# Decoder layer: self-attention, linear cross-attention and routed experts

A Trainium2 kernel in raw Bass, and a series of changes to it. Each change is traced through the code, then its result is given.

The batch of 16 is handled as 8 pairs. `walk` runs `attention(0)` and then `iteration(j)`, in which eight steps `u` interleave the cross-attention tiles of pair `j`, the closing stages of pair `j - 1` and the self-attention of pair `j + 1`. Each engine issues its own instruction stream: PE multiplies into the PSUM tensors `pa`, `pf`, `pk` and `px`, act and dve evacuate them and compute the softmaxes and norms, gpsimd normalises and forms the low halves of split operands, and sync loads. All SBUF and PSUM tensors are fixed buffers, so counted semaphores (`then_inc` against `wait_ge`) order writers and readers. A second block then routes the tokens and runs the experts.

## The inputs

The reference program's inputs, by name, type and shape:

~~~text
x: float32 [16, 64, 512]
ctx_4096: float32 [16, 64, 512]
L0_attn_Wq: float32 [512, 512]
L0_attn_Wk: float32 [512, 128]
L0_attn_Wv: float32 [512, 128]
L0_attn_Wo: float32 [512, 512]
L0_xattn_Wq: float32 [512, 64]
L0_xattn_Wkv: float32 [1024, 64]
L0_xattn_Wout: float32 [64, 512]
L0_xattn_b_out: float32 [64]
L0_xattn_g: float32 [1, 64, 1]
L0_ffn_gate_w: float32 [16, 512]
L0_ffn_bias: float32 [16]
L0_ffn_Wg: float32 [16, 256, 512]
L0_ffn_Wu: float32 [16, 256, 512]
L0_ffn_Wd: float32 [16, 512, 256]
L0_ffn_Sg: float32 [256, 512]
L0_ffn_Su: float32 [256, 512]
L0_ffn_Sd: float32 [512, 256]
~~~

## The kernel

This version passes the check below. Parts that the changes do not touch are left out, as marked.

~~~python
from contextlib import ExitStack
import concourse.bass as bass
import concourse.mybir as mybir
import numpy as np
F32, F16, BF16 = mybir.dt.float32, mybir.dt.float16, mybir.dt.bfloat16
ALU = mybir.AluOpType
ACT = mybir.ActivationFunctionType
AX = mybir.AxisListType
B, S, H = 16, 64, 512
PAIRS = B // 2
HC = H // 128
NHQ, NHKV, D = 32, 8, 16
REP = NHQ // NHKV
NKV = NHKV * D
XH, XD = 8, 64
E, TOPK, I = 16, 4, 256
EPS = 1e-5
WS = 64.0
NEG = -1e30
WEXP = 2 * I * HC + H * I // 128
ZS = 16.0
def due(count):
    return not isinstance(count, int) or count > 0
def decoder_layer(nc, d):
    ctx = ExitStack()
    with ctx:
        def sb(name, shape, dt=F32):
            return ctx.enter_context(nc.sbuf_tensor(name, shape, dt))
        pairs_stack = ExitStack()
        def sb_pairs(name, shape, dt=F32):
            return pairs_stack.enter_context(nc.sbuf_tensor(name, shape, dt))
        def sem(name):
            return ctx.enter_context(nc.semaphore(name))
# ... lines 34 to 116 left out
        pa = ctx.enter_context(nc.psum_tensor("pa", [128, 1536], F32))
        pf = ctx.enter_context(nc.psum_tensor("pf", [128, 512], F32))
        pk = ctx.enter_context(nc.psum_tensor("pk", [128, 1024], F32))
        px = ctx.enter_context(nc.psum_tensor("px", [128, 1024], F32))
# ... lines 121 to 128 left out
        s_amax, s_asub, s_aexp, s_asum, s_arec = (sem(n) for n in ("s_amax", "s_asub", "s_aexp", "s_asum", "s_arec"))
        s_anorm, s_pt, s_pts, s_pv, s_ot, s_wo = (sem(n) for n in ("s_anorm", "s_pt", "s_pts", "s_pv", "s_ot", "s_wo"))
        s_ln1, s_rs1 = sem("s_ln1"), sem("s_rs1")
        s_ch, s_cl, s_x1h, s_x1l = (sem(n) for n in ("s_ch", "s_cl", "s_x1h", "s_x1l"))
        s_kmm, s_kmax, s_kneg, s_kexp, s_ktr, s_kts = (sem(n) for n in ("s_kmm", "s_kmax", "s_kneg", "s_kexp", "s_ktr", "s_kts"))
        s_kx, s_kxs, s_m, s_krec, s_mts = (sem(n) for n in ("s_kx", "s_kxs", "s_m", "s_krec", "s_mts"))
        s_qmm, s_qmax, s_qsub, s_qexp, s_qsum, s_qrec = (sem(n) for n in ("s_qmm", "s_qmax", "s_qsub", "s_qexp", "s_qsum", "s_qrec"))
        s_qnorm, s_qtr, s_xq = (sem(n) for n in ("s_qnorm", "s_qtr", "s_xq"))
        s_fin, s_oc, s_osq, s_var, s_vln, s_rst = (sem(n) for n in ("s_fin", "s_oc", "s_osq", "s_var", "s_vln", "s_rst"))
        s_ln2, s_rs2, s_x2st, s_x2t, s_xfh, s_xfl, s_gate, s_score = (
# ... lines 139 to 144 left out
        SETA, SETV = 5, 15
        def walk(eng, attention, iteration):
            attention(0)
            iteration(0, True, True, False)
            iteration(1, True, True, True)
            with eng.Fori(2, PAIRS - 1) as j:
                iteration(j, True, True, True)
            iteration(PAIRS - 1, False, True, True)
            iteration(PAIRS, False, False, True)
        def q_tile(j, u, lag):
            v = u - 2 - lag
            return (j, v) if v >= 0 else (j - 1, v + 8)
        def q_runs(j, u, lag, keys, prev):
            return keys if u - 2 - lag >= 0 else prev
        CONSTS = [("ident", ident), ("rope", rope), ("kmask", kmask), ("mask_q", mask_q_in), ("mask_k", mask_k_in),
                  ("onesbd", onesbd)]
        RAW = [("wqkv", w_in), ("wo", wo), ("xw", xw_in), ("wv", wv_in), ("wout", wout_in), ("xvec", xvec),
               ("gw", gw_in), ("gbias", gbias), ("before", before)]
        with nc.Block() as block:
            @block.sync
            def _(sp):
# ... lines 166 to 172 left out
                def load_k(j):
                    if due(2 * j):
                        sp.wait_ge(s_cl, 2 * j)
                    sp.dma_start(ctx_st[:], d["ctx"][bass.ds(j, 1)].rearrange("o p h -> (o p) h")).then_inc(s_ld_c, 16)
                    if due(j):
                        sp.wait_ge(s_kx, j)
                    sp.dma_start(ctxt_st[:], d["ctxt"][bass.ds(j, 1)].rearrange("o p c t -> (o p) c t")).then_inc(s_ld_ct, 16)
                def iteration(j, attend, keys, prev):
                    if attend:
                        load_a(j + 1)
                        load_k(j + 1)
# ... lines 184 to 193 left out
            def _(pe):
                def qkv(j):
# ... lines 196 to 202 left out
                    for lo, n in ((0, 512), (512, 256)):
                        for i, (x, w) in enumerate(parts):
                            for c in range(HC):
                                mm = pe.matmul(pa[:, lo:lo + n], x[:, c, :], w[:, c, lo:lo + n],
                                               start=(i == 0 and c == 0), stop=(i == 2 and c == HC - 1))
                    mm.then_inc(s_qkv, 1)
                def turn_qk(j):
# ... lines 210 to 228 left out
                PT_BANK = [1024, 0, 512, 1024]
                def turn_prob(j, t):
                    b, half = t // 2, t % 2
                    pe.wait_ge(s_anorm, 2 * j + b + 1)
                    if t == 1:
                        pe.wait_ge(s_asub, 2 * j + 2)
# ... lines 235 to 252 left out
                def out_proj(j):
                    pe.wait_ge(s_ot, j + 1)
                    for r in range(REP):
                        mm = pe.matmul(pa[:, 512:1024], o_t[:, r].rearrange("p b q -> p (b q)"), wo[:, r, :],
                                       start=(r == 0), stop=(r == REP - 1))
                    mm.then_inc(s_wo, 1)
# ... lines 259 to 267 left out
                def k_product(j, u):
                    b, dt = u // 4, u % 4
                    if dt == 0:
                        pe.wait_ge(s_cl, 2 * j + b + 1)
                    if due(8 * j + u):
                        pe.wait_ge(s_kexp, 8 * j + u)
# ... lines 274 to 300 left out
                def q_product(j, u):
                    b, nt = u // 4, u % 4
                    if nt == 0:
                        pe.wait_ge(s_x1l, 2 * j + b + 1)
                    if due(8 * j + u):
                        pe.wait_ge(s_qsub, 8 * j + u)
# ... lines 307 to 309 left out
                def q_turn(j, u):
                    pe.wait_ge(s_qnorm, 8 * j + u + 1)
                    if due(8 * j + u):
                        pe.wait_ge(s_xq, 8 * j + u)
# ... lines 314 to 324 left out
                def variance(j):
                    pe.wait_ge(s_osq, j + 1)
                    pe.matmul(pf[:], onesbd[:], osq[:], start=True, stop=True).then_inc(s_var, 1)
                def turn_x2(j):
                    pe.wait_ge(s_ln2, 4 * j + 4)
                    pe.wait_ge(s_vln, j + 1)
                    for c in range(HC):
                        mm = pe.transpose(pf[:, 128 * c:128 * c + 128], x2_st[:, 128 * c:128 * c + 128], ident[:])
                    mm.then_inc(s_x2t, 1)
                def gate(j):
                    pe.wait_ge(s_xfl, j + 1)
                    pe.wait_ge(s_xfh, j + 1)
                    parts = [(xf_h, gw_h), (xf_h, gw_l), (xf_l, gw_h), (xf_l, gw_l)]
                    for i, (x, w) in enumerate(parts):
                        for c in range(HC):
                            mm = pe.matmul(pf[:, 0:E], x[:, bass.ds(j, 1), c, :].rearrange("p o t -> p (o t)"), w[:, c, :],
                                           start=(i == 0 and c == 0), stop=(i == 3 and c == HC - 1))
                    mm.then_inc(s_gate, 1)
                def iteration(j, attend, keys, prev):
                    for u in range(8):
                        qj, qu = q_tile(j, u, 0)
                        tj, tu = q_tile(j, u, 1)
                        if keys:
                            k_product(j, u)
                        if q_runs(j, u, 0, keys, prev):
                            q_product(qj, qu)
                        if prev:
                            if u == 0:
                                k_contract(j - 1)
                            if u == 3:
                                final(j - 1)
                            if u == 5:
                                turn_x2(j - 1)
                            if u == 6:
                                gate(j - 1)
                        if attend:
                            if u == 5:
                                turn_prob(j + 1, 0)
                                turn_prob(j + 1, 1)
                            if u == 6:
                                turn_prob(j + 1, 2)
                                turn_prob(j + 1, 3)
                            if u == 7:
                                weigh_values(j + 1)
                        if keys:
                            k_turn(j, u)
                        if q_runs(j, u, 1, keys, prev):
                            q_turn(tj, tu)
                        if prev:
                            if u == 1:
                                k_matrix(j - 1)
                            if u == 3:
                                variance(j - 1)
                        if attend:
                            if u == 0:
                                qkv(j + 1)
                            if u == 1:
                                turn_qk(j + 1)
                            if u == 2:
                                scores(j + 1, 0)
                            if u == 3:
                                scores(j + 1, 1)
                            if u == 7:
                                out_proj(j + 1)
# ... lines 389 to 399 left out
            def _(act):
                def split_x(j):
                    act.wait_ge(s_ld_xt, 16 * (j + 1))
                    if due(j):
                        act.wait_ge(s_qkv, j)
                    act.activation(xt_h[:], xt_st[:], ACT.Copy).then_inc(s_xh, 1)
# ... lines 406 to 414 left out
                def q_out(j):
                    act.wait_ge(s_qkt, j + 1)
                    if due(2 * j):
                        act.wait_ge(s_sc, 2 * j)
                    act.activation(q_t[:].rearrange("p b r q -> p r b q"),
                                   pa[:, 1024:1536].rearrange("p (r b q) -> p r b q", r=REP, b=2), ACT.Copy).then_inc(s_qts, 1)
                def a_exp(j, b):
                    act.wait_ge(s_asub, 2 * j + b + 1)
                    act.activation(prob[:, b], prob[:, b], ACT.Exp, scale=D ** -0.5).then_inc(s_aexp, 1)
                PT_BANK = [1024, 0, 512, 1024]
                def prob_out(j, t):
                    b, half = t // 2, t % 2
                    act.wait_ge(s_pt, 4 * j + t + 1)
                    if t == 0:
                        if due(j):
                            act.wait_ge(s_pv, j)
                    act.activation(prob_t[:, b, 2 * half:2 * half + 2, :].rearrange("p g c -> p (g c)"),
                                   pa[:, PT_BANK[t]:PT_BANK[t] + 512], ACT.Copy).then_inc(s_pts, 1)
                def o_out(j):
                    act.wait_ge(s_pv, j + 1)
                    if due(j):
                        act.wait_ge(s_wo, j)
                    act.activation(o_t[:].rearrange("p r b q -> p b r q"),
                                   pa[:, 0:512].rearrange("p (b r q) -> p b r q", r=REP, b=2), ACT.Copy).then_inc(s_ot, 1)
                def root1(j):
                    act.wait_ge(s_ln1, 4 * j + 3)
                    act.activation(ln1[:], mv1[:, 1:2], ACT.Ln, bias=eps[:]).then_inc(s_rs1, 1)
                    act.wait_ge(s_rs1, 2 * j + 1)
                    act.activation(rstd1[:], ln1[:], ACT.Exp, scale=-0.5).then_inc(s_rs1, 1)
                def split_c(j, b):
                    act.wait_ge(s_ld_c, 16 * (j + 1))
                    if due(8 * j - 4 + 4 * b):
                        act.wait_ge(s_kmm, 8 * j - 4 + 4 * b)
                    act.activation(cs[64 * b:64 * b + 64, b, :], ctx_st[64 * b:64 * b + 64, :], ACT.Copy).then_inc(s_ch, 1)
                def split_x1(j, b):
                    act.wait_ge(s_ln1, 4 * j + 4)
                    if due(8 * j - 4 + 4 * b):
                        act.wait_ge(s_qmm, 8 * j - 4 + 4 * b)
                    act.activation(xs[64 * b:64 * b + 64, b, :],
                                   xres[64 * b:64 * b + 64, bass.ds(j, 1), :].rearrange("p o h -> p (o h)"),
                                   ACT.Copy).then_inc(s_x1h, 1)
                def k_exp(j, u):
                    b, dt = u // 4, u % 4
                    act.wait_ge(s_kmax, 8 * j + u + 1)
                    if due(8 * j + u - 1):
                        act.wait_ge(s_ktr, 8 * j + u - 1)
                    if u == 0:
                        if due(j):
                            act.wait_ge(s_krec, j)
                    act.activation(k_e[:, u % 2, :], pk[:, 0:512], ACT.Exp, bias=kmx[:, u:u + 1], scale=-1.0,
                                   accum_out=ksum[:, dt, b:b + 1]).then_inc(s_kexp, 1)
                def k_out(j, u):
                    b, dt = u // 4, u % 4
                    act.wait_ge(s_ktr, 8 * j + u + 1)
                    if u == 0:
                        if due(j):
                            act.wait_ge(s_kx, j)
                    act.activation(k_t[:, b, :, 128 * dt:128 * dt + 128],
                                   pk[:, 512:1024].rearrange("p (t c) -> p t c", t=4), ACT.Copy).then_inc(s_kts, 1)
                def kx_out(j):
                    act.wait_ge(s_kx, j + 1)
                    if due(j):
                        act.wait_ge(s_m, j)
                    act.activation(kx[:], pf[:], ACT.Copy).then_inc(s_kxs, 1)
                def q_exp(j, u):
                    act.wait_ge(s_qsub, 8 * j + u + 1)
                    act.activation(q_e[:, u % 2, :], q_e[:, u % 2, :], ACT.Exp, scale=1 / WS).then_inc(s_qexp, 1)
# ... lines 482 to 489 left out
                def centre(j):
                    act.wait_ge(s_fin, j + 1)
                    if due(4 * j - 3):
                        act.wait_ge(s_ln2, 4 * j - 3)
                    act.activation(oc[:], pf[:], ACT.Identity, bias=bc[:]).then_inc(s_oc, 1)
                    act.wait_ge(s_oc, j + 1)
                    act.activation(osq[:], oc[:], ACT.Square).then_inc(s_osq, 1)
                def root_o(j):
                    act.wait_ge(s_var, j + 1)
                    act.activation(ort[:], pf[:], ACT.Ln, bias=eps[:]).then_inc(s_vln, 1)
                    act.wait_ge(s_vln, j + 1)
                    act.activation(ort[:], ort[:], ACT.Exp, scale=-0.5).then_inc(s_rst, 1)
                def root2(j):
                    act.wait_ge(s_ln2, 4 * j + 3)
                    act.activation(ln2[:], mv2[:, 1:2], ACT.Ln, bias=eps[:]).then_inc(s_rs2, 1)
                    act.wait_ge(s_rs2, 2 * j + 1)
                    act.activation(rstd2[:], ln2[:], ACT.Exp, scale=-0.5).then_inc(s_rs2, 1)
                def x2t_hi(j):
                    act.wait_ge(s_x2t, j + 1)
                    act.activation(xf_h[:, bass.ds(j, 1)].rearrange("p o c t -> p (o c t)"), pf[:], ACT.Copy).then_inc(s_xfh, 1)
                def score_out(j):
                    act.wait_ge(s_gate, j + 1)
                    act.activation(score[:, bass.ds(j, 1), :].rearrange("p o e -> p (o e)"), pf[:, 0:E], ACT.Exp,
                                   scale=-1 / WS).then_inc(s_score, 1)
                def attention(j):
                    split_x(j)
                    values(j)
                    q_out(j)
                    a_exp(j, 0)
                    a_exp(j, 1)
                    for t in range(4):
                        prob_out(j, t)
                    o_out(j)
                    split_c(j, 0)
                    split_c(j, 1)
                    root1(j)
                    split_x1(j, 0)
                    split_x1(j, 1)
                def iteration(j, attend, keys, prev):
                    for u in range(8):
                        qj, qu = q_tile(j, u, 0)
                        tj, tu = q_tile(j, u, 2)
                        if attend and u == 0:
                            split_x(j + 1)
                        if prev and keys and u == 0:
                            root1(j)
                        if q_runs(j, u, 2, keys, prev):
                            q_tout(tj, tu)
                        if keys:
                            k_exp(j, u)
                        if prev:
                            if u == 1:
                                kx_out(j - 1)
                            if u == 4:
                                root_o(j - 1)
                        if q_runs(j, u, 0, keys, prev):
                            q_exp(qj, qu)
                        if keys and prev and u == 1:
                            split_x1(j, 0)
                        if keys:
                            k_out(j, u)
                        if keys and prev and u == 0:
                            split_c(j, 1)
                        if keys and prev and u == 2:
                            split_x1(j, 1)
                        if prev:
                            if u == 3:
                                centre(j - 1)
                            if u == 4:
                                root2(j - 1)
                            if u == 5:
                                x2t_hi(j - 1)
                            if u == 6:
                                score_out(j - 1)
                        if attend:
                            if u == 1:
                                values(j + 1)
                            if u == 2:
                                q_out(j + 1)
                            if u in (3, 4):
                                a_exp(j + 1, u - 3)
                            if u == 5:
                                prob_out(j + 1, 0)
                                prob_out(j + 1, 1)
                            if u == 6:
                                prob_out(j + 1, 2)
                                prob_out(j + 1, 3)
                                split_c(j + 1, 0)
                            if u == 7:
                                o_out(j + 1)
                act.preload_act_table_set("natural_log_exp_and_others")
                act.wait_ge(s_wraw, 16 * len(RAW))
                for lo in range(0, HC, 2):
                    act.activation(wqkv_h[:, lo:lo + 2, :], w_in[:, lo:lo + 2, :], ACT.Copy, scale=WS).then_inc(s_seta, 1)
                act.activation(xwq_h[:], xw_in[:, 0, :], ACT.Copy, scale=WS).then_inc(s_seta, 1)
                act.activation(xwk_h[:], xw_in[:, 1, :], ACT.Copy, scale=-1.0).then_inc(s_seta, 1)
                act.activation(gw_h[:], gw_in[:], ACT.Copy, scale=WS).then_inc(s_seta, 1)
                act.wait_ge(s_setv, SETV)
                walk(act, attention, iteration)
            @block.vector
            def _(dve):
                def rotate(j):
                    dve.wait_ge(s_qkv, j + 1)
                    if due(j):
                        dve.wait_ge(s_qkt, j)
                    qk = pa[:, 0:H + NKV].rearrange("p (a b c) -> p a b c", b=2, c=8)
                    n = NHQ + NHKV
                    dve.tensor_tensor(qk_cos[:].rearrange("p a b c -> p a (b c)"), qk.rearrange("p a b c -> p a (b c)"),
                                      rope[:, 0, :].unsqueeze(1).to_broadcast([128, n, 16]), ALU.mult).then_inc(s_rope, 1)
                    for half in range(2):
                        dve.tensor_tensor(qk_sin[:, :, half, :], qk[:, :, 1 - half, :],
                                          rope[:, 1, 8 * half:8 * half + 8].unsqueeze(1).to_broadcast([128, n, 8]),
                                          ALU.mult).then_inc(s_rope, 1)
                    dve.wait_ge(s_rope, 4 * j + 3)
                    dve.tensor_tensor(qk_cos[:], qk_cos[:], qk_sin[:], ALU.add).then_inc(s_rope, 1)
                def key_blocks(j):
                    dve.wait_ge(s_qkt, j + 1)
                    if due(2 * j):
                        dve.wait_ge(s_sc, 2 * j)
                    dve.tensor_tensor(kbd[:],
                                      pa[:, 768:896].rearrange("p (b m) -> p b m", b=2).unsqueeze(2).to_broadcast([128, 2, NHKV, S]),
                                      kmask[:].unsqueeze(1).unsqueeze(3).to_broadcast([128, 2, NHKV, S]), ALU.mult).then_inc(s_kbd, 1)
                def a_softmax(j, b):
                    sc = pa[:, 0:1024].rearrange("p (g m) -> p g m", m=S)
                    dve.wait_ge(s_sc, 2 * j + b + 1)
                    dve.tensor_reduce(amax[:, b, :], sc, AX.X, ALU.max).then_inc(s_amax, 1)
                    dve.wait_ge(s_amax, 2 * j + b + 1)
                    if due(4 * j - 2 + 2 * b):
                        dve.wait_ge(s_pt, 4 * j - 2 + 2 * b)
                    dve.tensor_tensor(prob[:, b], sc, amax[:, b, :].unsqueeze(2).to_broadcast([128, 16, S]),
                                      ALU.subtract).then_inc(s_asub, 1)
                def a_total(j, b):
                    dve.wait_ge(s_aexp, 2 * j + b + 1)
                    dve.tensor_reduce(asum[:, b, :], prob[:, b], AX.X, ALU.add).then_inc(s_asum, 1)
                    dve.wait_ge(s_asum, 2 * j + b + 1)
                    if due(2 * j - 1 + b):
                        dve.wait_ge(s_anorm, 2 * j - 1 + b)
                    dve.reciprocal(arec[:, b, :], asum[:, b, :]).then_inc(s_arec, 1)
                def norm1_stats(j):
                    dve.wait_ge(s_wo, j + 1)
                    dve.wait_ge(s_ld_x, 16 * (j + 1))
                    dve.tensor_tensor(y1[:], pa[:, 512:1024], x_st[:], ALU.add).then_inc(s_ln1, 1)
                    dve.wait_ge(s_ln1, 4 * j + 1)
                    dve.bn_stats(st1[:], y1[:]).then_inc(s_ln1, 1)
                    dve.wait_ge(s_ln1, 4 * j + 2)
                    dve.memset(pause[:], 0.0)
                    dve.bn_aggr(mv1[:], st1[:]).then_inc(s_ln1, 1)
                def norm1(j):
                    dve.wait_ge(s_rs1, 2 * j + 2)
                    dve.tensor_scalar(xres[:, bass.ds(j, 1), :].rearrange("p o h -> p (o h)"), y1[:], mv1[:, 0:1], rstd1[:],
                                      ALU.subtract, ALU.mult).then_inc(s_ln1, 1)
                def k_max(j, u):
                    dve.wait_ge(s_kmm, 8 * j + u + 1)
                    if due(8 * j - 7 + u):
                        dve.wait_ge(s_kexp, 8 * j - 7 + u)
                    dve.tensor_reduce(kmx[:, u:u + 1], pk[:, 0:512], AX.X, ALU.min).then_inc(s_kmax, 1)
                def q_max(j, u):
                    q = px[:, 0:512].rearrange("p (h d) -> p h d", d=XD)
                    dve.wait_ge(s_qmm, 8 * j + u + 1)
                    dve.tensor_reduce(qmx[:, u, :], q, AX.X, ALU.max).then_inc(s_qmax, 1)
                    dve.wait_ge(s_qmax, 8 * j + u + 1)
                    if due(8 * j + u - 1):
                        dve.wait_ge(s_qtr, 8 * j + u - 1)
                    dve.tensor_tensor(q_e[:, u % 2, :].rearrange("p (h d) -> p h d", d=XD), q,
                                      qmx[:, u, :].unsqueeze(2).to_broadcast([128, XH, XD]), ALU.subtract).then_inc(s_qsub, 1)
                def q_total(j, u):
                    dve.wait_ge(s_qexp, 8 * j + u + 1)
                    dve.tensor_reduce(qsum[:, u, :], q_e[:, u % 2, :].rearrange("p (h d) -> p h d", d=XD), AX.X,
                                      ALU.add).then_inc(s_qsum, 1)
                    dve.wait_ge(s_qsum, 8 * j + u + 1)
                    if due(8 * j - 7 + u):
                        dve.wait_ge(s_qnorm, 8 * j - 7 + u)
                    dve.reciprocal(qrec[:, u, :], qsum[:, u, :]).then_inc(s_qrec, 1)
                def k_sums(j):
                    dve.wait_ge(s_kexp, 8 * j + 8)
                    if due(j):
                        dve.wait_ge(s_mts, j)
                    dve.reciprocal(krec[:], ksum[:]).then_inc(s_krec, 1)
                def m_out(j):
                    dve.wait_ge(s_m, j + 1)
                    dve.wait_ge(s_krec, j + 1)
                    if due(j):
                        dve.wait_ge(s_fin, j)
                    dve.scalar_tensor_tensor(m_t[:].rearrange("p t b o -> p (t b) o"),
                                             pf[:].rearrange("p (g o) -> p g o", o=XD), XD ** -0.5,
                                             krec[:].rearrange("p t b -> p (t b)").unsqueeze(2).to_broadcast([128, 8, XD]),
                                             ALU.mult, ALU.mult).then_inc(s_mts, 1)
                def norm2_stats(j):
                    dve.wait_ge(s_rst, j + 1)
                    dve.scalar_tensor_tensor(y2[:], oc[:], xvec[:, 1:2], ort[:], ALU.mult, ALU.mult).then_inc(s_ln2, 1)
                    dve.wait_ge(s_ln2, 4 * j + 1)
                    dve.tensor_tensor(y2[:], y2[:], xres[:, bass.ds(j, 1), :].rearrange("p o h -> p (o h)"),
                                      ALU.add).then_inc(s_y2, 1)
                    dve.wait_ge(s_y2, j + 1)
                    dve.bn_stats(st2[:], y2[:]).then_inc(s_ln2, 1)
                    dve.wait_ge(s_ln2, 4 * j + 2)
                    dve.memset(pause[:], 0.0)
                    dve.bn_aggr(mv2[:], st2[:]).then_inc(s_ln2, 1)
                def norm2(j):
                    dve.wait_ge(s_rs2, 2 * j + 2)
                    if due(j):
                        dve.wait_ge(s_x2st, j)
                    dve.tensor_scalar(x2_st[:], y2[:], mv2[:, 0:1], rstd2[:], ALU.subtract, ALU.mult).then_inc(s_ln2, 1)
                def x2t_lo(j):
                    dve.wait_ge(s_xfh, j + 1)
                    dve.tensor_tensor(xf_l[:, bass.ds(j, 1)].rearrange("p o c t -> p (o c t)"), pf[:],
                                      xf_h[:, bass.ds(j, 1)].rearrange("p o c t -> p (o c t)"), ALU.subtract).then_inc(s_xfl, 1)
                def attention(j):
                    rotate(j)
                    key_blocks(j)
                    for b in range(2):
                        a_softmax(j, b)
                    for b in range(2):
                        a_total(j, b)
                    norm1_stats(j)
                    norm1(j)
                def iteration(j, attend, keys, prev):
                    for u in range(8):
                        qj, qu = q_tile(j, u, 0)
                        tj, tu = q_tile(j, u, 1)
                        if u == 0 and prev:
                            k_sums(j - 1)
                        if keys:
                            k_max(j, u)
                        if q_runs(j, u, 0, keys, prev):
                            q_max(qj, qu)
                        if keys and prev and u == 0:
                            norm1_stats(j)
                        if prev:
                            if u == 2:
                                m_out(j - 1)
                            if u == 5:
                                norm2(j - 1)
                            if u == 6:
                                x2t_lo(j - 1)
                        if q_runs(j, u, 1, keys, prev):
                            q_total(tj, tu)
                        if keys and prev and u == 0:
                            norm1(j)
                        if attend:
                            if u == 1:
                                rotate(j + 1)
                            if u == 2:
                                key_blocks(j + 1)
                            if u == 3:
                                a_softmax(j + 1, 0)
                            if u == 4:
                                a_total(j + 1, 0)
                                a_softmax(j + 1, 1)
                            if u == 5:
                                a_total(j + 1, 1)
                        if prev and u == 4:
                            norm2_stats(j - 1)
                dve.memset(vbd[:], 0.0).then_inc(s_setv, 1)
                dve.memset(pbd[:], 0.0).then_inc(s_setv, 1)
                dve.memset(eps[:], EPS).then_inc(s_setv, 1)
                dve.wait_ge(s_wraw, 16 * len(RAW))
                dve.wait_ge(s_const, 16 * len(CONSTS))
                dve.wait_ge(s_seta, SETA)
                for raw, hi, lo in ((w_in[:], wqkv_h[:], wqkv_l[:]), (xw_in[:, 0, :], xwq_h[:], xwq_l[:]),
                                    (gw_in[:], gw_h[:], gw_l[:])):
                    dve.scalar_tensor_tensor(lo, raw, WS, hi, ALU.mult, ALU.subtract).then_inc(s_setv, 1)
                dve.scalar_tensor_tensor(xwk_l[:], xw_in[:, 1, :], -1.0, xwk_h[:], ALU.mult, ALU.subtract).then_inc(s_setv, 1)
                dve.tensor_reduce(bmean[:], xvec[:, 2:2 + XD], AX.X, ALU.add).then_inc(s_setv, 1)
                dve.wait_ge(s_setp, 1)
                dve.tensor_reduce(pmean[:], pf[:].rearrange("p (h o) -> p h o", o=XD), AX.X, ALU.add).then_inc(s_setv, 1)
                dve.wait_ge(s_setv, 9)
                dve.scalar_tensor_tensor(bc[:], bmean[:], -1 / XD, xvec[:, 0:1], ALU.mult, ALU.add).then_inc(s_setv, 1)
                dve.tensor_scalar(pmean[:], pmean[:], 1 / XD, None, ALU.mult).then_inc(s_setv, 1)
                dve.wait_ge(s_setv, 11)
                for b in range(2):
                    rows = slice(64 * b, 64 * b + 64)
                    dve.tensor_tensor(pbd[rows, :, b, :], pf[rows, :].rearrange("p (h o) -> p h o", o=XD),
                                      pmean[rows, :].unsqueeze(2).to_broadcast([64, XH, XD]), ALU.subtract).then_inc(s_setv, 1)
                dve.tensor_copy(mask_q[:], mask_q_in).then_inc(s_setv, 1)
                dve.tensor_copy(mask_k[:], mask_k_in).then_inc(s_setv, 1)
                walk(dve, attention, iteration)
            @block.gpsimd
            def _(pool):
                def a_norm(j, b):
                    pool.wait_ge(s_arec, 2 * j + b + 1)
                    pool.tensor_tensor(prob[:, b], prob[:, b], arec[:, b, :].unsqueeze(2).to_broadcast([128, 16, S]),
                                       ALU.mult).then_inc(s_anorm, 1)
                def q_norm(j, u):
                    pool.wait_ge(s_qrec, 8 * j + u + 1)
                    q = q_e[:, u % 2, :].rearrange("p (h d) -> p h d", d=XD)
                    pool.tensor_tensor(q, q, qrec[:, u, :].unsqueeze(2).to_broadcast([128, XH, XD]),
                                       ALU.mult).then_inc(s_qnorm, 1)
                def keep_x2(j):
                    pool.wait_ge(s_ln2, 4 * j + 4)
                    pool.wait_ge(s_x2t, j + 1)
                    pool.tensor_copy(xres[:, bass.ds(j, 1), :].rearrange("p o h -> p (o h)"), x2_st[:]).then_inc(s_x2st, 1)
                def split_x(j):
                    pool.wait_ge(s_ld_xt, 16 * (j + 1))
                    pool.wait_ge(s_xh, j + 1)
                    if due(j):
                        pool.wait_ge(s_qkv, j)
                    pool.tensor_tensor(xt_l[:], xt_st[:], xt_h[:], ALU.subtract).then_inc(s_xl, 1)
                def split_c(j, b):
                    pool.wait_ge(s_ch, 2 * j + b + 1)
                    if due(8 * j - 4 + 4 * b):
                        pool.wait_ge(s_kmm, 8 * j - 4 + 4 * b)
                    pool.tensor_tensor(cs[64 - 64 * b:128 - 64 * b, b, :], ctx_st[64 * b:64 * b + 64, :],
                                       cs[64 * b:64 * b + 64, b, :], ALU.subtract).then_inc(s_cl, 1)
                def split_x1(j, b):
                    pool.wait_ge(s_x1h, 2 * j + b + 1)
                    if due(8 * j - 4 + 4 * b):
                        pool.wait_ge(s_qmm, 8 * j - 4 + 4 * b)
                    pool.tensor_tensor(xs[64 - 64 * b:128 - 64 * b, b, :],
                                       xres[64 * b:64 * b + 64, bass.ds(j, 1), :].rearrange("p o h -> p (o h)"),
                                       xs[64 * b:64 * b + 64, b, :], ALU.subtract).then_inc(s_x1l, 1)
                def attention(j):
                    split_x(j)
                    a_norm(j, 0)
                    a_norm(j, 1)
                    pool.wait_ge(s_anorm, 2 * j + 2)
                    split_c(j, 0)
                    pool.wait_ge(s_cl, 2 * j + 1)
                    split_c(j, 1)
                    pool.wait_ge(s_cl, 2 * j + 2)
                    split_x1(j, 0)
                    pool.wait_ge(s_x1l, 2 * j + 1)
                    split_x1(j, 1)
                    pool.wait_ge(s_x1l, 2 * j + 2)
                def iteration(j, attend, keys, prev):
                    for u in range(8):
                        tj, tu = q_tile(j, u, 1)
                        if attend and u == 0:
                            split_x(j + 1)
                        if keys and prev:
                            if u == 1:
                                pool.wait_ge(s_cl, 2 * j + 2)
                            if u in (2, 3):
                                if due(2 * j + u - 1):
                                    pool.wait_ge(s_x1l, 2 * j + u - 1)
                        if attend and u == 7:
                            pool.wait_ge(s_cl, 2 * j + 3)
                        if q_runs(j, u, 1, keys, prev):
                            q_norm(tj, tu)
                        if keys and prev:
                            if u < 3:
                                if due(8 * j + u - 2):
                                    pool.wait_ge(s_qnorm, 8 * j + u - 2)
                            if u == 0:
                                split_c(j, 1)
                            if u in (1, 2):
                                split_x1(j, u - 1)
                        if attend:
                            if u in (4, 5):
                                a_norm(j + 1, u - 4)
                            if u == 6:
                                if due(8 * j + u - 2):
                                    pool.wait_ge(s_qnorm, 8 * j + u - 2)
                                split_c(j + 1, 0)
                        if prev and u == 5:
                            keep_x2(j - 1)
                walk(pool, attention, iteration)
        pairs_stack.close()
        w_h = sb("w_h", [128, 2, WEXP], F16)
        w_l = sb("w_l", [128, 2, WEXP], F16)
        sg = sb("sg", [128, 2, I])
        z = sb("z", [128, 2, I])
        z_h = sb("z_h", [128, 2, 128], F16)
        z_l = sb("z_l", [128, 2, 128], F16)
        sig = sb("sig", [128, PAIRS, E])
        rank = sb("rank", [128, PAIRS, E])
        total = sb("total", [128, PAIRS])
        st3 = sb("st3", [128, PAIRS, 6])
        mv3 = sb("mv3", [128, PAIRS, 2])
        ln3 = sb("ln3", [128, PAIRS, 1])
        rstd3 = sb("rstd3", [128, PAIRS, 1])
        y3 = sb("y3", [128, 2, H])
        cmp_gt = sb("cmp_gt", [128, PAIRS, E, E])
        cmp_eq = sb("cmp_eq", [128, PAIRS, E, E])
        def experts(eng, one):
            for par in range(2):
                one(par, par, 0)
            with eng.Fori(1, E // 2) as p:
                for par in range(2):
                    one(2 * p + par, par, p)
            one(E, 0, E // 2)
        with nc.Block() as block:
            @block.sync
            def _(sp):
                def one(e, par, p):
                    if due(e - 1):
                        sp.wait_ge(s_wlo, e - 1)
                    sp.dma_start(w_raw[:, par], d["wexp"][bass.ds(e, 1)].rearrange("o p c -> (o p) c")).then_inc(s_ldw[par], 16)
                experts(sp, one)
# ... lines 879 to 884 left out
            def _(pe):
                def one(e, par, p):
                    pe.wait_ge(s_whi, e + 1)
                    pe.wait_ge(s_wlo, e + 1)
                    for i in range(PAIRS + 1):
                        if i < PAIRS:
                            if due(8 * e + i - 1):
                                pe.wait_ge(s_z, 8 * e + i - 1)
                            for n, (x, w) in enumerate(((xf_h, w_h), (xf_h, w_l), (xf_l, w_h))):
                                for c in range(HC):
                                    mm = pe.matmul(pgu[:, i % 2, :], x[:, i, c, :], w[:, par, 512 * c:512 * c + 512],
                                                   start=(n == 0 and c == 0), stop=(n == 2 and c == HC - 1))
                            mm.then_inc(s_gu, 1)
                        if i >= 1:
# ... lines 899 to 908 left out
                            for n, (x, w) in enumerate(((z_h, w_h), (z_h, w_l), (z_l, w_h))):
                                for c in range(2):
                                    mm = pe.matmul(py[:, t % 2, :], x[:, c, :], w[:, par, 2048 + 512 * c:2560 + 512 * c],
                                                   start=(n == 0 and c == 0), stop=(n == 2 and c == 1))
                            mm.then_inc(s_y, 1)
                experts(pe, one)
# ... lines 915 to 942 left out
                def step(ins):
                    nonlocal steps
                    ins.then_inc(s_route, 1)
                    steps += 1
                    dve.wait_ge(s_route, steps)
                def by_expert(a):
                    return a.unsqueeze(2).to_broadcast([128, PAIRS, E, E])
# ... lines 950 to 1003 left out
def layouts(i):
# ... lines 1005 to 1019 left out
    mask_q = np.tile(np.eye(S, dtype=np.float32), (1, 2))
# ... lines 1021 to 1041 left out
def kernel(**inputs):
# ... lines 1043 to 1046 left out
    d = {n[:-5]: nc.dram_tensor(n, a.shape, mybir.dt.from_np(a.dtype), kind="ExternalInput").ap() for n, a in arrays.items()}
    d["out"] = nc.dram_tensor("out_dram", (PAIRS, 128, H), F32, kind="ExternalOutput").ap()
# ... lines 1049 to 1052 left out
~~~

## The check

Each version is built for the chip and then run in the instruction-level simulator with its race detector on. The run must end, and the outputs must be finite and agree with the reference within bounds. A version can fail by a data race (a PSUM bank conflict among them), a semaphore race, a deadlock, NaN or inf, wrong values, a read of memory that it has not written, or a refusal by the build. The simulator fills memory that was never written with NaN and refuses most reads of bytes that still belong to an earlier tile.

## Change 1, to the kernel above

~~~diff
--- before.py
+++ after.py
@@ -540,26 +540,26 @@
                         if prev:
                             if u == 1:
                                 kx_out(j - 1)
-                            if u == 4:
+                            if u == 5:
                                 root_o(j - 1)
+                        if keys:
+                            k_exp(j, u)
                         if q_runs(j, u, 0, keys, prev):
                             q_exp(qj, qu)
-                        if keys and prev and u == 1:
-                            split_x1(j, 0)
-                        if keys:
-                            k_out(j, u)
-                        if keys and prev and u == 0:
-                            split_c(j, 1)
-                        if keys and prev and u == 2:
-                            split_x1(j, 1)
+                        if keys and prev:
+                            if u == 0:
+                                split_c(j, 1)
+                                root1(j)
+                            if u in (1, 2):
+                                split_x1(j, u - 1)
                         if prev:
-                            if u == 3:
+                            if u == 4:
                                 centre(j - 1)
-                            if u == 4:
+                            if u == 5:
                                 root2(j - 1)
-                            if u == 5:
+                            if u == 6:
                                 x2t_hi(j - 1)
-                            if u == 6:
+                            if u == 7:
                                 score_out(j - 1)
                         if attend:
                             if u == 1:
@@ -572,11 +572,9 @@
                                 prob_out(j + 1, 0)
                                 prob_out(j + 1, 1)
                             if u == 6:
+                                split_c(j + 1, 0)
                                 prob_out(j + 1, 2)
                                 prob_out(j + 1, 3)
-                                split_c(j + 1, 0)
-                            if u == 7:
-                                o_out(j + 1)
                 act.preload_act_table_set("natural_log_exp_and_others")
                 act.wait_ge(s_wraw, 16 * len(RAW))
                 for lo in range(0, HC, 2):
~~~

The change reorders act's `iteration`: it moves `root_o`, `centre`, `root2`, `x2t_hi` and `score_out` one `u` later, adds `k_exp` and `root1` calls, and removes the `k_out` and `o_out` calls. Two things are to be checked: whether `s_kts` and `s_ot` reach every count waited for, and whether act reaches `root_o(j - 1)` without needing a `k_max` that dve issues after `norm2_stats(j - 1)`.

`k_out` increments `s_kts` and `o_out` increments `s_ot`; the diff deletes both calls from the loop. `attention(0)` still gives `s_ot` its 1, but `out_proj(1)`, at `u == 7` of iteration 0, waits for 2, so the first place fails. At the second, `k_exp(j, 5)` precedes `root_o(j - 1)` and needs `k_max(j, 5)`, which dve issues behind `norm2_stats(j - 1)`; that waits for the `s_rst` of `root_o(j - 1)`. This circle needs `prev`, first true in iteration 1.

A third line acts sooner. The loop keeps its `k_exp(j, u)` and gains another after the `prev` block. At `u == 0` of iteration 0 `prev` is false, so the calls are adjacent. Each waits only for `s_kmax` at 1, and each writes `k_e[:, 0, :]` and `ksum[:, 0, 0:1]`. No wait on `s_kexp` separates them, so the second write is unordered against the first, seven steps before `out_proj(1)`. `s_kexp` also rises twice per tile, so the 8 in `k_sums(0)` covers four tiles.

Verdict: it fails with a data race.

Result: the version failed with a data race.

~~~text
RaceCondition: Single-core race (core 0)
WRITE(k_e) without proper synchronization with prior op WRITE(k_e) which is Activation instruction #26, but this WRITE is only synchronized with Activation instructions through #22.
Prior Instruction I-1427 : ACT Activation wait:S[s_kmax]>=1 out=[dt.float32@k_e_set:[[1024, 128], [1, 512]], dt.float32@ksum_set:[[8, 128], [1, 1]]] in=[dt.float32@pk_set:[[1024, 128], [1, 512]], dt.float32@kmx_set:[[8, 128], [1, 1]], -1, 0] func=ActivationFunctionType.Exp  update:S[s_kexp]++1
Current Instruction I-1429 : ACT Activation wait:S[s_kmax]>=1 out=[dt.float32@k_e_set:[[1024, 128], [1, 512]], dt.float32@ksum_set:[[8, 128], [1, 1]]] in=[dt.float32@pk_set:[[1024, 128], [1, 512]], dt.float32@kmx_set:[[8, 128], [1, 1]], -1, 0] func=ActivationFunctionType.Exp  update:S[s_kexp]++1
~~~

## Change 2, to the kernel above

~~~diff
--- before.py
+++ after.py
@@ -802,34 +802,18 @@
                     split_x(j)
                     a_norm(j, 0)
                     a_norm(j, 1)
-                    pool.wait_ge(s_anorm, 2 * j + 2)
                     split_c(j, 0)
-                    pool.wait_ge(s_cl, 2 * j + 1)
                     split_c(j, 1)
-                    pool.wait_ge(s_cl, 2 * j + 2)
                     split_x1(j, 0)
-                    pool.wait_ge(s_x1l, 2 * j + 1)
                     split_x1(j, 1)
-                    pool.wait_ge(s_x1l, 2 * j + 2)
                 def iteration(j, attend, keys, prev):
                     for u in range(8):
                         tj, tu = q_tile(j, u, 1)
                         if attend and u == 0:
                             split_x(j + 1)
-                        if keys and prev:
-                            if u == 1:
-                                pool.wait_ge(s_cl, 2 * j + 2)
-                            if u in (2, 3):
-                                if due(2 * j + u - 1):
-                                    pool.wait_ge(s_x1l, 2 * j + u - 1)
-                        if attend and u == 7:
-                            pool.wait_ge(s_cl, 2 * j + 3)
                         if q_runs(j, u, 1, keys, prev):
                             q_norm(tj, tu)
                         if keys and prev:
-                            if u < 3:
-                                if due(8 * j + u - 2):
-                                    pool.wait_ge(s_qnorm, 8 * j + u - 2)
                             if u == 0:
                                 split_c(j, 1)
                             if u in (1, 2):
@@ -838,8 +822,6 @@
                             if u in (4, 5):
                                 a_norm(j + 1, u - 4)
                             if u == 6:
-                                if due(8 * j + u - 2):
-                                    pool.wait_ge(s_qnorm, 8 * j + u - 2)
                                 split_c(j + 1, 0)
                         if prev and u == 5:
                             keep_x2(j - 1)
~~~

The change removes the waits of the gpsimd queue on its own `s_anorm`, `s_cl`, `s_x1l` and `s_qnorm`. Two things are to be checked: whether no gpsimd instruction touches bytes of `cs`, `xs`, `prob` or `q_e` that a preceding, possibly unfinished one writes or reads on other partitions, and whether each count of `s_cl` and `s_x1l` still tells `k_product` and `q_product` that their operands are complete.

In `split_c(j, b)` the read `cs[64 * b:64 * b + 64, b, :]` and the write `cs[64 - 64 * b:128 - 64 * b, b, :]` share one index `b`, and `split_x1` treats `xs` alike. `a_norm` and `q_norm` work in place, each core on its own partitions. No byte passes between cores. For the second place, the Trainium skill's GPSIMD Engine Reference completes an instruction only when all eight cores are done, and each completion adds 1, so the counts stand.

That page also says a core starts the next Pool instruction once its own share is finished. `split_x1(0, 1)` writes `xs` rows 0–63 from rows 64–127, so core 0 reads partitions 64–79. With `pool.wait_ge(s_x1l, 2 * j + 2)` gone, `split_x(1)` follows over 128 partitions, and its core 4 reads 64–79. It waits on `s_ld_xt`, `s_xh` and `s_qkv`, which signal a load, act's `xt_h` copy and a projection, not `split_x1(0, 1)`. Two cores read one sixteen-partition group unordered, a race although the bytes differ.

Verdict: it fails with a data race.

Result: the version failed with a data race.

~~~text
RaceCondition: Serialization hazard (Pool instruction with Q7 core 0 reading SBUF partitions 64-79 then Pool instruction with Q7 core 4 reading SBUF partitions 64-79): the earlier instruction is Pool instruction #12 and engine Pool is only synchronized with Pool instructions through #8 when the current instruction issues; two Q7 cores both reading, or both writing, the same 16 SBUF partitions at the same time can corrupt data and hang the Pool engine (seen on trn2 hardware). Make the Pool engine wait for the earlier instruction's completion before it issues the current one.
Earlier instruction:
I-2826 :  PL TensorTensor wait:S[s_x1h]>=2 out=[dt.float16@xs_set+512:[[1024, 64], [1, 512]]] in=[dt.float32@xres_set+262144:[[4096, 64], [1, 512]], dt.float16@xs_set+66048:[[1024, 64], [1, 512]]] op=AluOpType.subtract  update:S[s_x1l]++1
[cut]
~~~

## Change 3, to the kernel above

~~~diff
--- before.py
+++ after.py
@@ -738,7 +738,7 @@
                                 a_softmax(j + 1, 1)
                             if u == 5:
                                 a_total(j + 1, 1)
-                        if prev and u == 4:
+                        if prev and u == 5:
                             norm2_stats(j - 1)
                 dve.memset(vbd[:], 0.0).then_inc(s_setv, 1)
                 dve.memset(pbd[:], 0.0).then_inc(s_setv, 1)
@@ -841,7 +841,7 @@
                                 if due(8 * j + u - 2):
                                     pool.wait_ge(s_qnorm, 8 * j + u - 2)
                                 split_c(j + 1, 0)
-                        if prev and u == 5:
+                        if prev and u == 7:
                             keep_x2(j - 1)
                 walk(pool, attention, iteration)
         pairs_stack.close()
~~~

The change moves `norm2_stats(j - 1)` on dve from `u == 4` to the end of `u == 5`, and `keep_x2(j - 1)` on gpsimd from `u == 5` to `u == 7`. Two things are to be checked: whether the `s_rs2` count that `norm2(j - 1)` awaits can be reached from instructions dve issues before it, and whether `keep_x2(j - 1)` reads `x2_st` before `norm2(j)` overwrites it.

For pair 0, `norm2` opens with `dve.wait_ge(s_rs2, 2 * j + 2)`, a wait for 2. Both increments come from `root2(0)` on act, which opens with `act.wait_ge(s_ln2, 4 * j + 3)`, a wait for 3. Those three come from `norm2_stats(0)`: its `scalar_tensor_tensor`, `bn_stats` and `bn_aggr`. In dve's loop `norm2(j - 1)` runs at `u == 5` ahead of the `attend` calls, and `norm2_stats(j - 1)` is now the last call of that same `u`. Iteration 0 has `prev` false, so iteration 1 begins with `s_ln2` and `s_rs2` both at 0.

`keep_x2(j - 1)` adds 1 to `s_x2st` when its copy of `x2_st` completes, and `norm2(j)` waits for `s_x2st` at `j` before it writes. That count covers the copy from any step, so the second place holds.

In iteration 1 dve stops in `norm2(0)` with `s_rs2` at 0 of 2. Act stops in `root2(0)` with `s_ln2` at 0 of 3. The missing three increments are queued on dve behind the stopped `norm2(0)`, which closes the circle.

Verdict: it deadlocks.

Result: the version deadlocked.

~~~text
DeadlockException: Deadlock detected!
simulate(): machine quiescent with 14 timeline(s) still parked — deadlock:
  Core 0: DVE waits for ACT, ACT waits for DVE.
  The program has branches, so an instruction said to be still to come may never run.
  Core 0: DVE is stuck at I-2303 (TensorScalarPtr, kernel.py:692): s_rs2 (Sem162) is 0 and must be >= 2. ACT I-1598 (Activation, kernel.py:504) would add 1, but ACT is stuck at it; 7 more instructions would add to it.
  Core 0: ACT is stuck at I-1598 (Activation, kernel.py:504): s_ln2 (Sem161) is 0 and must be >= 3. DVE I-
~~~

## Change 4, to the kernel above

~~~diff
--- before.py
+++ after.py
@@ -827,9 +827,6 @@
                         if q_runs(j, u, 1, keys, prev):
                             q_norm(tj, tu)
                         if keys and prev:
-                            if u < 3:
-                                if due(8 * j + u - 2):
-                                    pool.wait_ge(s_qnorm, 8 * j + u - 2)
                             if u == 0:
                                 split_c(j, 1)
                             if u in (1, 2):
~~~

The change removes gpsimd's wait on `s_qnorm` between `q_norm` and the `split_c` or `split_x1` that follows it at `u < 3`. Two things are to be checked: whether the bytes `split_c` and `split_x1` access are disjoint from those a still-running `q_norm` reads or writes, and whether `s_qnorm`, `s_cl` and `s_x1l` counts still mean finished data to `q_turn`, `k_product` and `q_product`.

`split_c(j, 1)` reads `ctx_st` and `cs[64:128, 1, :]` and writes `cs[0:64, 1, :]`; `split_x1` uses `xres` and `xs`; `q_norm` touches `q_e` and `qrec`. The bytes are disjoint. Each call carries its own increment, and the Trainium skill's GPSIMD Engine Reference holds completion until all eight cores signal, so the three counts still mean finished data.

What remains is which core reads which partitions. At `u == 0` of iteration 1, `q_norm(0, 5)` covers 128 partitions, with core 4 reading 64–79. `split_c(1, 1)` follows and writes rows 0–63 from rows 64–127, so core 0 reads 64–79. By that page core 0 starts it once its own share of `q_norm` ends. The deleted wait asked for `s_qnorm` at 8 + 0 - 2 = 6, the completion of `q_norm(0, 5)`. The waits left are `s_kmm` at 8 and `s_ch` at 4. Act's copy follows `k_out(1, 0)`, whose `k_turn(1, 0)` PE issues before `q_turn(0, 5)` awaits that 6. Two cores can read one partition group together, a data race.

Verdict: it fails with a data race.

Result: the version failed with a data race.

~~~text
RaceCondition: Serialization hazard (Pool instruction with Q7 core 4 reading SBUF partitions 64-79 then Pool instruction with Q7 core 0 reading SBUF partitions 64-79): the earlier instruction is Pool instruction #23 and engine Pool is only synchronized with Pool instructions through #21 when the current instruction issues; two Q7 cores both reading, or both writing, the same 16 SBUF partitions at the same time can corrupt data and hang the Pool engine (seen on trn2 hardware). Make the Pool engine wait for the earlier instruction's completion before it issues the current one.
Earlier instruction:
I-2860 :  PL TensorTensor wait:S[s_qrec]>=6 out=[dt.float32@q_e_set+512:[[1024, 128], [1, 512]]] in=[dt.float32@q_e_set+512:[[1024, 128], [1, 512]], dt.float32@qrec_set+40:[[64, 128], [1, 8], [0, 64]]] op=AluOpType.mult  update:S[s_qnorm]++1
[cut]
~~~
